# A change to a kernel

A Trainium2 kernel in raw Bass. Each change is traced through the code before it is run; then its result is given, and at the end why.

## The inputs

From the reference program:

~~~python
kernel_name = 'mk_early_fusion_embed_d1_tok_img768_r4_34a771'
~~~

The reference program's inputs, by name, type and shape:

~~~text
x: float32 [8, 3, 518, 518]
x_txt: int32 [8, 32]
L0_tok_conv_w: float32 [192, 3, 16, 16]
L0_tok_conv_b: float32 [192]
L0_tok_pos_table: float32 [1024, 192]
L0_txt_weight: float32 [192, 50257]
L0_attn_W_attn: float32 [192, 576]
L0_attn_b_attn: float32 [576]
L0_attn_P_q: float32 [192, 96]
L0_attn_P_k: float32 [192, 96]
L0_attn_P_v: float32 [192, 96]
L0_attn_W_back: float32 [96, 192]
L0_attn_W_proj: float32 [192, 192]
L0_attn_b_proj: float32 [192]
L0_ffn_w1: float32 [768, 192]
L0_ffn_g1: float32 [192]
L0_ffn_w2: float32 [192, 768]
L0_ffn_g2: float32 [768]
~~~

## The kernel

This version passes the check below. Parts that the changes do not touch are left out, as marked.

~~~python
from contextlib import ExitStack
import concourse.bass as bass
import numpy as np
from concourse import mybir
F32 = mybir.dt.float32
BF16 = mybir.dt.bfloat16
F16 = mybir.dt.float16
I32 = mybir.dt.int32
ALU = mybir.AluOpType
ACT = mybir.ActivationFunctionType
AX_X = mybir.AxisListType.X
P = 128
B, C_IN, IMG, PATCH = 8, 3, 518, 16
SIDE = IMG // PATCH
NPATCH = SIDE * SIDE
NTXT = 32
S = NPATCH + NTXT
D, DC, H = 192, 96, 12
HD = DC // H
DH = D // 2
DFF = 768
KC = C_IN * PATCH * PATCH
KT = KC // P
NT = NPATCH // P
NTT = NT + 1
GRP = 4
W = GRP * P
HALVES = NT // GRP
# ... lines 29 to 32 left out
MROW = 96
KALL = MROW + 4
EXP_SHIFT = 10.375
VW = HD + 1
VP = 3
TOK = B * S
CT = TOK // P
FT = DFF // P
UPW = DFF // 2
NEG = -1.0e30
MAGIC = 1.5 * 2.0 ** 23
LN_EPS, RMS_EPS, Q_EPS = 1e-5, 1e-6, 1e-5
PARTS_Q = (0, 1, 2, 0, 1, 0)
PARTS_K = (0, 0, 0, 1, 1, 2)
def s2_chunks(j):
    left = S - P * j
    n = -(-left // 512)
    w = -(-left // (n * 32)) * 32
    return [(c * w, min(w, left - c * w)) for c in range(n)]
ORDER = range(NT, -1, -1)
CHUNKS = [(j, a, w) for j in ORDER for a, w in s2_chunks(j)]
NS2 = len(CHUNKS)
DONE_AT = [max(n for n, c in enumerate(CHUNKS) if c[0] == j) + 1 for j in range(NTT)]
POFF = [sum(S - P * i for i in range(j)) for j in range(NTT)]
# ... lines 57 to 66 stand in the diff
DVE_CHUNKS = [n for n in range(NS2) if n not in POOL_CHUNKS]
def low_counts(n):
    back = 0 if n >= 0 else 1
    last = n + back * NS2
    return [sum(c <= last for c in chunks) - back * len(chunks) for chunks in (DVE_CHUNKS, POOL_CHUNKS)]
HEADS = B * H
CR = H * VW
# ... lines 74 to 82 stand in the diff
SINCE = (1, 3, 2)
NORM, QUANT = 7, 5
def early_fusion_kernel(nc, xT, idx, conv_w, conv_b, pos, emb, w_attn, p_q, p_k, p_v, w_back, w_proj, b_proj,
                        spread_rows, row_of_ones, w1, g1, w2, g2, out):
    q_dram = nc.dram_tensor("q_stacked", (B * DC, NPART, S), BF16, kind="Internal").ap()
    k_dram = nc.dram_tensor("k_stacked", (B * DC, NPART, S), BF16, kind="Internal").ap()
    v_dram = nc.dram_tensor("v_tiles", (B, H, P, NTT, VW, VP), BF16, kind="Internal").ap()
    c_dram = nc.dram_tensor("context", (HEADS, VW * VP, S), F32, kind="Internal").ap()
    h_dram = nc.dram_tensor("embedded", (B, S, D), F32, kind="Internal").ap()
    h2_dram = nc.dram_tensor("attended", (TOK, D), F32, kind="Internal").ap()
    with ExitStack() as ctx:
        def sb(name, shape, dt=F32):
            return ctx.enter_context(nc.sbuf_tensor(name, shape, dt))
        def sem(name):
            return ctx.enter_context(nc.semaphore(name))
        psum = ctx.enter_context(nc.psum_tensor("psum", [P, 8, 512], F32))
# ... lines 99 to 101 left out
        ones = sb("ones", [P, P])
        halfneg = sb("halfneg", [P, GRP])
        idx_sb = sb("idx_sb", [P, TXT_TILES], I32)
        txt = sb("txt", [P, TXT_TILES, D])
        convw = sb("convw", [P, KT, D])
        posb = sb("posb", [P, NT, D])
        convb = sb("convb", [P, D])
        wat = sb("wat", [DH, 6, D + 1])
        pqkv = sb("pqkv", [DH, 6, DC])
        wqkv = sb("wqkv", [DH + 1, 2, 3, DC])
        wbt = sb("wbt", [DH, 2, CR])
        wpj = sb("wpj", [DH, 2, D])
        wout = sb("wout", [CR + 1, D])
        w1f = sb("w1f", [DH, 2, DFF])
        w2f = sb("w2f", [P, FT, D])
        w1q = sb("w1q", [DH, 2, DFF], BF16)
        w2q = sb("w2q", [P, FT, D], BF16)
        g1b = sb("g1b", [P, D])
        g2b = sb("g2b", [P, DFF])
        wsum = sb("wsum", [P, 2])
        wscale = sb("wscale", [P, 2])
        winv = sb("winv", [P, 2])
        wdq = sb("wdq", [P, 2])
        shared = sb("shared", [P, SHARED])
        taken = [0]
        def region(shape, dt=F32):
# ... lines 128 to 130 left out
            assert taken[0] <= SHARED
# ... lines 132 to 140 left out
        hA = sb("hA", [P, RING2, GRP, D])
# ... lines 142 to 145 left out
        zA = sb("zA", [P, GRP, D])
        zT = sb("zT", [DH + 1, 2, W])
        split = sb("split", [DC, 2, 3, W], BF16)
        rest = sb("rest", [DC, 2, W])
        vA = sb("vA", [P, H, GRP, VW, VP], BF16)
        vrest = sb("vrest", [P, GRP, H, HD])
        qs = sb("qs", [P, RING3, S], BF16)
        ks = sb("ks", [P, RING3, S], BF16)
# ... lines 154 to 161 left out
        cx = region([RING2, VP, S])[0:CR]
        cxs = sb("cxs", [CR, S])
        sums = sb("sums", [HEADS, S])
        rsums = sb("rsums", [HEADS, S])
        spread = sb("spread", [HEADS, RING2, CR])
        cxn = sb("cxn", [CR + 1, S])
        hB = sb("hB", [P, RING2, NTT, D])
        taken[0] = 0
        hC = region([RING3, CGRP, D])
        gl = region([CGRP, DFF])
        uF = region([RING3, CGRP, DFF])
        oC = region([RING3, CGRP, D])
        uC = region([CGRP, D])
        tC = region([CGRP, D])
        sq = region([DFF])
        xqF = region([CGRP, DFF], BF16)
        x2T = region([CGRP, FT, P], BF16)
        xqC = region([CGRP, D], BF16)
        x1T = region([2, CGRP * P], BF16)[0:DH]
        bnC = sb("bnC", [P, CGRP, 6])
        mvC = sb("mvC", [P, CGRP, 2])
        nC = sb("nC", [P, NORM, CGRP])
        peak1, peak2 = sb("peak1", [P, CGRP]), sb("peak2", [P, CGRP])
        qC = sb("qC", [P, 2, QUANT, CGRP])
# ... lines 186 to 195 stand in the diff
        eps_added, rstd_ready = sem("eps_added"), sem("rstd_ready")
        z_ready, zT_done, zT_copied = sem("z_ready"), sem("zT_done"), sem("zT_copied")
        qk_done, v_done = sem("qk_done"), sem("v_done")
        hi_ready, rest_ready = sem("hi_ready"), sem("rest_ready")
        mid_ready, lo_ready = sem("mid_ready"), sem("lo_ready")
        vhi_ready, vrest_ready, vmid_ready, v_copied = (sem("vhi_ready"), sem("vrest_ready"), sem("vmid_ready"),
                                                        sem("v_copied"))
        h_stored = [sem("h_stored0"), sem("h_stored1")]
        qk_stored, v_stored = sem("qk_stored"), sem("v_stored")
        qkv_loaded = [sem(f"qkv_loaded{i}") for i in range(RING3)]
        s1_done, s1_read = sem("s1_done"), sem("s1_read")
        parts_step, parts_ready = sem("parts_step"), sem("parts_ready")
# ... lines 208 to 255 left out
        def low_part(eng, n, j, a, w):
            rows = P if j < NT else NTXT
            cols = slice(POFF[j] + a, POFF[j] + a + w)
            return eng.tensor_tensor(wlo[0:rows, cols], w32[0:rows, n % RING5, 0:w], whi[0:rows, cols], ALU.subtract)
        convP = [psum[:, i, 0:D] for i in range(RING2)]
        zTP = [psum[0:DH, 2 + a, :] for a in range(2)]
        qkP = [psum[0:DC, 4 + i, :] for i in range(2)]
        vP = psum[:, 6, 0:GRP * DC].rearrange("p (t c) -> p t c", t=GRP)
        s1P = [psum[:, 2 * i:2 * i + 2, :].rearrange("p a b -> p (a b)") for i in range(RING2)]
        s2P = [psum[:, 4 + i, :] for i in range(RING3)]
        avP = psum[0:96, 7, :]
        spreadP = [psum[0:CR, 4 + i, 0:S // 3] for i in range(RING3)]
        projP = [psum[:, i, 0:D] for i in range(RING3)]
        x1TP = psum[0:DH, 0, 0:CGRP * P].bitcast(BF16).rearrange("p (a t) -> p a t", a=2)
# ... lines 270 to 297 stand in the diff
                if b is None:
                    sp.wait_ge(h_ready, RING2 + NGRP * GRP + tiles)
                    for t in range(tiles):
                        for bb in range(GRP):
                            sp.dma_start(h_dram[GRP * t + bb, NPATCH:S, :],
                                         hA[NTXT * bb:NTXT * bb + NTXT, 0, t, :]).then_inc(h_stored[0], 16)
                else:
                    sp.wait_ge(h_ready, g * GRP + RING2 + tiles)
                    sp.dma_start(h_dram[bass.ds(b, 1), lo:hi, :].rearrange("a (t p) d -> (a p) t d", p=P),
                                 hA[:, half]).then_inc(h_stored[half], 16)
                sp.wait_ge(hi_ready, g * 2 + 2)
                sp.wait_ge(mid_ready, g * 2 + 2)
                sp.wait_ge(lo_ready, g * 2 + 2)
                for which, dram, parts in ((0, q_dram, PARTS_Q), (1, k_dram, PARTS_K)):
                    for slot in range(NPART):
# ... lines 313 to 316 left out
                        else:
                            sp.dma_start(dram[bass.ds(b * DC, DC), slot, lo:hi], src).then_inc(qk_stored, 16)
                sp.wait_ge(v_copied, g + 2)
                if b is None:
                    for t in range(tiles):
                        for bb in range(GRP):
                            sp.dma_start(v_dram[GRP * t + bb, :, 0:NTXT, NT].rearrange("h p c v -> p h (c v)"),
# ... lines 324 to 330 left out
                    g = b * HALVES + half
                    if prefetch:
                        sp.wait_ge(conv_done, g * GRP + GRP)
                        sp.dma_start(xt[:, half], xT[bass.ds(g + RING2, 1)].rearrange("a p k t -> (a p) k t")
                                     ).then_inc(x_loaded[half], 16)
                    store_group(g, b, half, GRP)
            with sp.Fori(0, B - 1) as b:
                batch_stores(b, True)
            batch_stores(B - 1, False)
            store_group(NGRP, None, 0, TXT_TILES)
            sp.wait_ge(h_stored[0], 16 * (1 + B + B))
# ... lines 342 to 347 stand in the diff
                                 ).then_inc(qkv_loaded[k], 16)
                v_head = v_dram.rearrange("b h p t c v -> (b h) p t (c v)")[bass.ds(seq, 1)]
                sp.dma_start(vs[:, k, 0:NT, :], v_head[:, :, 0:NT].rearrange("a p t c -> (a p) t c")
                             ).then_inc(qkv_loaded[k], 16)
                sp.dma_start(vs[0:NTXT, k, NT, :], v_head[:, 0:NTXT, NT].rearrange("a p c -> (a p) c")
                             ).then_inc(qkv_loaded[k], 16)
            for k in range(RING3):
                load_head(k, k)
            def head_io(seq, k, lap, first, last):
                sp.wait_ge(av_read, seq + 2)
                for r, (q0, w) in enumerate(RUNS):
# ... lines 359 to 366 left out
            def load_batch(b, k):
# ... lines 368 to 371 left out
                sp.dma_start(hB[:, k, 0:NT, :],
                             h_dram[bass.ds(b, 1), 0:NPATCH, :].rearrange("a (t p) d -> (a p) t d", p=P)
                             ).then_inc(batch_loaded[k], 16)
                sp.dma_start(hB[0:NTXT, k, NT, :], h_dram[bass.ds(b, 1), NPATCH:S, :].rearrange("a t d -> (a t) d")
                             ).then_inc(batch_loaded[k], 16)
            def store_batch(b, k, lap, more):
                sp.wait_ge(h2_ready, b * NTT + NTT + RING3)
                rows = b * S
                image = slice(rows, rows + NPATCH) if isinstance(b, int) else bass.ds(rows, NPATCH)
                text = slice(rows + NPATCH, rows + S) if isinstance(b, int) else bass.ds(rows + NPATCH, NTXT)
                sp.dma_start(h2_dram[image, :].rearrange("(t p) d -> p t d", p=P), hB[:, k, 0:NT, :]
                             ).then_inc(h2_stored[k], 16)
                sp.dma_start(h2_dram[text, :], hB[0:NTXT, k, NT, :]).then_inc(h2_stored[k], 16)
# ... lines 385 to 396 left out
            def load_group(rows, r):
                sp.dma_start(hC[:, r], h2_dram[rows, :].rearrange("(k p) d -> p k d", p=P)).then_inc(hC_loaded[r], 16)
            for g in range(RING3):
                load_group(slice(g * CGRP * P, (g + 1) * CGRP * P), g)
            def group_io(g, r, lap):
                sp.wait_ge(out_done, g * CGRP + 2 * CGRP)
                rows = slice(g * CGRP * P, (g + 1) * CGRP * P) if isinstance(g, int) else bass.ds(g * (CGRP * P), CGRP * P)
                sp.dma_start(out[rows, :].rearrange("(k p) d -> p k d", p=P), oC[:, r]).then_inc(out_stored[r], 16)
# ... lines 405 to 410 left out
        def _(pool):
# ... lines 412 to 419 left out
            nc.gpsimd.memset(ident[:], 0.0).then_inc(const_step, 1)
            nc.gpsimd.memset(identf[:], 0.0).then_inc(const_step, 1)
            nc.gpsimd.memset(tri[:], 0.0).then_inc(const_step, 1)
            nc.gpsimd.memset(halfneg[:], -0.5).then_inc(const_step, 1)
            pool.wait_ge(const_step, 4)
            nc.gpsimd.affine_select(out=ident[:], in_=ident[:], compare_op=ALU.not_equal, fill=1.0, base=0,
                                    pattern=[[-1, P]], channel_multiplier=1).then_inc(const_step, 1)
            nc.gpsimd.affine_select(out=identf[:], in_=identf[:], compare_op=ALU.not_equal, fill=1.0, base=0,
                                    pattern=[[-1, P]], channel_multiplier=1).then_inc(const_step, 1)
            nc.gpsimd.affine_select(out=tri[:], in_=tri[:], compare_op=ALU.is_ge, fill=NEG, base=0,
                                    pattern=[[1, P]], channel_multiplier=-1).then_inc(const_step, 1)
            pool.wait_ge(idx_loaded, 16)
            for t in range(TXT_TILES):
# ... lines 433 to 438 stand in the diff
                nc.gpsimd.tensor_scalar(veA[:, 0:tiles], mvA[:, 0:tiles, 1], LN_EPS, None, ALU.add
                                        ).then_inc(eps_added, 1)
                pool.wait_ge(eps_added, g + 1)
                nc.gpsimd.tensor_tensor(rsA[:, 0:tiles], veA[:, 0:tiles], halfneg[:, 0:tiles], ALU.pow
                                        ).then_inc(rstd_ready, 1)
            with pool.Fori(0, NGRP) as g:
                rstd_group(g, GRP)
            rstd_group(NGRP, TXT_TILES)
            def low_parts(seq, k, lap, first, last):
                for m, n in enumerate(POOL_CHUNKS):
                    j, a, w = CHUNKS[n]
# ... lines 450 to 452 left out
            def sum_parts(b, k, lap):
                pool.wait_ge(batch_loaded[k], lap * 64 + 64)
                pool.wait_ge(cxn_ready, b * 3 + 3)
                nc.gpsimd.tensor_tensor(cxs[:], cx[:, k, 0, :], cx[:, k, 1, :], ALU.add).then_inc(cxs_step, 1)
                pool.wait_ge(cxs_step, b * 2 + 1)
                nc.gpsimd.tensor_tensor(cxs[:], cxs[:], cx[:, k, 2, :], ALU.add).then_inc(cxs_step, 1)
# ... lines 459 to 461 left out
            def norm_group(g):
                def link(m, ins):
                    ins.then_inc(norm_step, 1)
                    pool.wait_ge(norm_step, g * NORM + m + 1)
# ... lines 466 to 468 left out
                link(0, nc.gpsimd.tensor_scalar(nC[:, 0], var, LN_EPS, None, ALU.add))
                link(1, nc.gpsimd.tensor_tensor(nC[:, 1], nC[:, 0], halfneg[:, 0:CGRP], ALU.pow))
                link(2, nc.gpsimd.tensor_tensor(nC[:, 2], var, nC[:, 1], ALU.mult))
                link(3, nc.gpsimd.tensor_tensor(nC[:, 3], nC[:, 2], nC[:, 1], ALU.mult))
                own_wait(pool)
                link(4, nc.gpsimd.tensor_scalar(nC[:, 4], nC[:, 3], RMS_EPS, None, ALU.add))
                link(5, nc.gpsimd.tensor_tensor(nC[:, 5], nC[:, 4], halfneg[:, 0:CGRP], ALU.pow))
                nc.gpsimd.tensor_tensor(nC[:, 6], nC[:, 5], nC[:, 1], ALU.mult).then_inc(norm_step, 1)
            def hidden_group(g, r, follows):
                for k in range(CGRP):
# ... lines 479 to 481 left out
                    nc.gpsimd.tensor_tensor(uF[:, r, k, :], gl[:, k, :], g2b[:], ALU.mult).then_inc(scaled, 1)
# ... lines 483 to 486 left out
                nc.gpsimd.tensor_scalar(meansq[:], sumsq[:], 1.0 / DFF, RMS_EPS, ALU.mult, ALU.add).then_inc(rms2_step, 1)
                pool.wait_ge(rms2_step, g * 2 + 1 + 2)
                nc.gpsimd.tensor_tensor(rms2[:, r], meansq[:], halfneg[:, 0:CGRP], ALU.pow).then_inc(rms2_step, 1)
            def norms(g, r, lap):
                if left(g):
                    g1, r1, lap1 = ahead(1, g, r, lap)
                    hidden_group(g1, r1, left(g) > 1)
# ... lines 494 to 497 left out
        def _(act):
            def group_a(g, tiles):
                cols = tiles * P
                act.wait_ge(zT_done, g + 2)
                act.wait_ge(v_done, g + 1)
                for a in range(2):
                    nc.scalar.copy(zT[0:DH, a, 0:cols], zTP[a][:, 0:cols]).then_inc(zT_copied, 1)
                act.wait_ge(qk_stored, g * (16 * 2 * NPART) + 16 * 2 * NPART)
                for which in range(2):
                    act.wait_ge(qk_done, g * 2 + which + 1)
                    nc.scalar.copy(split[:, which, 0, 0:cols], qkP[which][:, 0:cols]).then_inc(hi_ready, 1)
# ... lines 509 to 515 stand in the diff
            group_a(NGRP, TXT_TILES)
            def maxima_in(seq, k):
                act.wait_ge(maxT_done, seq * 2 + 1)
                nc.scalar.copy(qs[MROW:MROW + 3, k, 0:NPATCH], s1P[0][MROW:MROW + 3, :]).then_inc(maxT_in, 1)
                act.wait_ge(maxT_done, seq * 2 + 2)
                nc.scalar.copy(qs[MROW:MROW + 3, k, NPATCH:S], s1P[1][MROW:MROW + 3, 0:NTXT]).then_inc(maxT_in, 1)
            def av_out(seq, k, lap):
                act.wait_ge(av_step, seq * NTT + NTT + NTT)
                act.wait_ge(av_stored[k], lap * 48 + 48)
                nc.scalar.copy(av[:, k, :], avP).then_inc(av_read, 1)
            def exps(seq, k, lap, first, last):
                for n, (j, a, w) in enumerate(CHUNKS):
                    rows = P if j < NT else NTXT
# ... lines 529 to 533 left out
                    nc.scalar.activation(w32[0:rows, n % RING5, 0:w], s2P[n % RING3][0:rows, 0:w], ACT.Exp)
                    if a == 0:
                        act.wait_ge(av_step, seq * NTT + NT - j + 1)
                    nc.scalar.activation(whi[0:rows, cols], s2P[n % RING3][0:rows, 0:w], ACT.Exp).then_inc(exp_done, 1)
                    if n == AV_OUT_AT and not first:
                        av_out(seq - 1, (k - 1) % RING3, lap if k else lap - 1)
                    if n == MAXIMA_IN_AT and not last:
                        maxima_in(seq + 1, (k + 1) % RING3)
                if last:
                    av_out(seq, k, lap)
            act.wait_ge(weights_step, WEIGHT_STEPS)
# ... lines 545 to 569 left out
                    if left(g):
                        square(g + 1, k)
            hidden_group(0)
            for k in range(CGRP):
                square(0, k)
            stage_c(act, hidden_and_down)
        @block.vector
        def _(dve):
            count = [0]
            def link(ins):
                count[0] += 1
                ins.then_inc(weights_step, 1)
# ... lines 582 to 613 stand in the diff
                    if text:
                        if t == 0:
                            dve.wait_ge(gathered, 16 * TXT_TILES)
                            dve.wait_ge(h_stored[0], 16 * B + 16)
                        nc.vector.tensor_copy(hA[:, half, t, :], txt[:, t, :]).then_inc(h_ready, 1)
                    else:
                        if t == 0:
                            dve.wait_ge(h_stored[half], b * 16 + 16)
                        dve.wait_ge(conv_done, n0 + t + 1)
                        nc.vector.tensor_tensor(hA[:, half, t, :], convP[t % RING2], posb[:, half * GRP + t, :], ALU.add
                                                ).then_inc(h_ready, 1)
                for t in range(tiles):
                    dve.wait_ge(h_ready, n0 + t + 1 + RING2)
                    nc.vector.bn_stats(bnA[:, t, :], hA[:, half, t, :]).then_inc(stats_done, 1)
                for t in range(tiles):
                    dve.wait_ge(stats_done, n0 + t + 1)
                    own_wait(dve)
                    last = nc.vector.bn_aggr(mvA[:, t, :], bnA[:, t, :])
                last.then_inc(aggr_done, 1)
            def normalise_group(g, half, tiles):
                dve.wait_ge(rstd_ready, g + 1)
                dve.wait_ge(zT_done, g + 1)
                for t in range(tiles):
                    nc.vector.tensor_scalar(zA[:, t, :], hA[:, half, t, :], mvA[:, t, 0:1], rsA[:, t:t + 1],
                                            ALU.subtract, ALU.mult).then_inc(z_ready, 1)
            def split_group(g, tiles):
                cols = tiles * P
                for which in range(2):
# ... lines 642 to 644 left out
                    nc.vector.tensor_tensor(rest[:, which, 0:cols], qkP[which][:, 0:cols], hi, ALU.subtract
# ... lines 646 to 649 left out
                    nc.vector.tensor_tensor(lo, rest[:, which, 0:cols], mid, ALU.subtract).then_inc(lo_ready, 1)
                dve.wait_ge(vhi_ready, g + 1)
                nc.vector.tensor_tensor(vrest[:, 0:tiles], v_psum(tiles), v_part(0, tiles), ALU.subtract
# ... lines 653 to 656 left out
                nc.vector.tensor_tensor(v_part(2, tiles), vrest[:, 0:tiles], v_part(1, tiles), ALU.subtract
# ... lines 658 to 660 left out
                for half in range(HALVES):
                    g = b * HALVES + half
                    normalise_group(g, half, GRP)
                    embed_group(b + half, 1 - half, GRP, False)
                    split_group(g, GRP)
            for g in range(NGRP - HALVES, NGRP):
                half = g % HALVES
                normalise_group(g, half, GRP)
                if g < NGRP - 1:
                    embed_group(B - 1, 1 - half, GRP, False)
                else:
                    embed_group(B, 0, TXT_TILES, True)
# ... lines 673 to 678 stand in the diff
                    rows = P if i < NT else NTXT
                    col = i + (k0 > 0)
                    dve.wait_ge(s1_done, seq * NS1 + u + 1)
                    nc.vector.tensor_reduce(nmax[0:rows, col:col + 1], s1P[u % RING2][0:rows, 0:w], AX_X, ALU.max,
                                            negate=True).then_inc(s1_read, 1)
            def split_maxima(seq):
                dve.wait_ge(s1_read, seq * NS1 + NS1 + RING2)
                nc.vector.tensor_tensor(nmax[0:NTXT, NT:NTT], nmax[0:NTXT, NT:NTT], nmax[0:NTXT, NTT:NTT + 1], ALU.min
                                        ).then_inc(parts_step, 1)
                dve.wait_ge(parts_step, seq * 4 + 1)
                nc.vector.tensor_copy(nmparts[:, :, 0], nmax[:, 0:NTT]).then_inc(parts_step, 1)
                dve.wait_ge(parts_step, seq * 4 + 2)
                nc.vector.tensor_tensor(nmrest[:], nmax[:, 0:NTT], nmparts[:, :, 0], ALU.subtract).then_inc(parts_step, 1)
# ... lines 692 to 694 left out
                nc.vector.tensor_tensor(nmparts[:, :, 2], nmrest[:], nmparts[:, :, 1], ALU.subtract
                                        ).then_inc(parts_ready, 1)
            def weights_and_maxima(seq, k, lap, first, last):
                for n in range(NS2 + 1):
                    uses = S1_AFTER.get(n, ())
                    if not last:
# ... lines 701 to 710 left out
            def normalise(b, k, lap):
                dve.wait_ge(cxs_step, b * 2 + 2)
                for c in range(3):
# ... lines 714 to 718 left out
                    nc.vector.tensor_tensor(cxn[0:CR, cols], cxs[:, cols], spreadP[c], ALU.mult).then_inc(cxn_ready, 1)
                for t in range(NTT):
                    n = b * NTT + t
                    rows = P if t < NT else NTXT
                    dve.wait_ge(proj_done, n + 1 + NTT)
                    nc.vector.tensor_tensor(hB[0:rows, k, t, :], projP[t % RING3][0:rows], hB[0:rows, k, t, :], ALU.add
                                            ).then_inc(h2_ready, 1)
            dve.wait_ge(sums_loaded, 16)
            nc.vector.reciprocal(rsums[:], sums[:]).then_inc(rsums_ready, 1)
# ... lines 728 to 731 left out
            def centre_group(g, r, lap):
# ... lines 733 to 735 left out
                for k in range(CGRP):
                    dve.wait_ge(statsC_done, g * CGRP + k + 1)
                    own_wait(dve)
                    last = nc.vector.bn_aggr(mvC[:, k, :], bnC[:, k, :])
                last.then_inc(aggrC_done, 1)
                dve.wait_ge(aggrC_done, g + 1)
                for k in range(CGRP):
                    nc.vector.scalar_tensor_tensor(out=uC[:, k, :], in0=hC[:, r, k, :], scalar=mvC[:, k, 0:1], in1=g1b[:],
                                                   op0=ALU.subtract, op1=ALU.mult).then_inc(centred, 1)
                for k in range(CGRP):
                    dve.wait_ge(centred, g * CGRP + k + 1)
                    nc.vector.tensor_reduce(peak1[:, k:k + 1], uC[:, k, :], AX_X, ALU.max, apply_absolute_value=True
                                            ).then_inc(peak1_done, 1)
            def scales(g, which, peak, factor):
                q = qC[:, which]
                def link(m, ins):
                    ins.then_inc(quant_step[which], 1)
                    dve.wait_ge(quant_step[which], g * QUANT + m + 1)
                link(0, nc.vector.tensor_tensor(q[:, 0], peak, factor, ALU.mult))
                link(1, nc.vector.tensor_scalar(q[:, 1], q[:, 0], Q_EPS, None, ALU.max))
                link(2, nc.vector.reciprocal(q[:, 2], q[:, 1]))
                link(3, nc.vector.scalar_tensor_tensor(out=q[:, 3], in0=q[:, 2], scalar=127.0, in1=factor,
                                                       op0=ALU.mult, op1=ALU.mult))
                nc.vector.tensor_scalar(q[:, 4], q[:, 1], wdq[:, which:which + 1], None, ALU.mult
                                        ).then_inc(quant_step[which], 1)
            def integers_of_tokens(g):
# ... lines 762 to 764 left out
                for k in range(CGRP):
                    nc.vector.tensor_scalar(tC[:, k, :], uC[:, k, :], qC[:, 0, 3, k:k + 1], MAGIC, ALU.mult, ALU.add
                                            ).then_inc(shifted1, 1)
                dve.wait_ge(x1T_done, g + 1)
                for k in range(CGRP):
                    dve.wait_ge(shifted1, g * CGRP + k + 1)
                    nc.vector.tensor_scalar(xqC[:, k, :], tC[:, k, :], MAGIC, None, ALU.subtract).then_inc(ints1, 1)
            def integers_of_hidden(g, r):
# ... lines 773 to 775 left out
                for k in range(CGRP):
                    nc.vector.tensor_scalar(uF[:, r, k, :], uF[:, r, k, :], qC[:, 1, 3, k:k + 1], MAGIC, ALU.mult, ALU.add
                                            ).then_inc(shifted2, 1)
                for k in range(CGRP):
                    dve.wait_ge(shifted2, g * CGRP + k + 1)
                    dve.wait_ge(x2T_done, g * CGRP + k + 1)
                    nc.vector.tensor_scalar(xqF[:, k, :], uF[:, r, k, :], MAGIC, None, ALU.subtract).then_inc(ints2, 1)
            def output_group(g, r, lap):
                dve.wait_ge(out_stored[r], lap * 16 + 16)
                dve.wait_ge(quant_step[1], g * QUANT + QUANT)
                for k in range(CGRP):
                    dve.wait_ge(down_done, g * CGRP + max(k + 1, 2))
                    nc.vector.scalar_tensor_tensor(out=oC[:, r, k, :], in0=downP[k], scalar=qC[:, 1, 4, k:k + 1],
                                                   in1=hC[:, r, k, :], op0=ALU.mult, op1=ALU.add).then_inc(out_done, 1)
            def peaks_of_hidden(g, r):
                for k in range(CGRP):
                    dve.wait_ge(scaled, g * CGRP + k + 1 + CGRP)
                    nc.vector.tensor_reduce(peak2[:, k:k + 1], uF[:, r, k, :], AX_X, ALU.max, apply_absolute_value=True
# ... lines 794 to 797 left out
                integers_of_hidden(g, r)
                if left(g) > 1:
                    centre_group(*ahead(2, g, r, lap))
                if left(g):
                    peaks_of_hidden(g + 1, (r + 1) % RING3)
                output_group(g, r, lap)
            centre_group(0, 0, 0)
            integers_of_tokens(0)
            centre_group(1, 1, 0)
            peaks_of_hidden(0, 0)
            stage_c(dve, quantise)
# ... lines 809 to 827 stand in the diff
                for t in tiles:
                    pe.wait_ge(h_ready, n0 + t + 1)
                    for k in range(KT):
                        last = mm(convP[t % RING2], xt[:, half, k, t * P:t * P + P], convw[:, k, :],
                                  start=k == 0, stop=k == KT - 1)
                    last.then_inc(conv_done, 1)
            def qkv_group(g, tiles, following=None):
                n0 = g * GRP
                pe.wait_ge(zT_copied, g * 2 + 2)
                for t in range(tiles):
                    pe.wait_ge(z_ready, n0 + t + 1)
                    for a in range(2):
                        last = nc.tensor.transpose(zTP[a][:, t * P:t * P + P], zA[:, t, a * DH:a * DH + DH], identf[:])
                last.then_inc(zT_done, 1)
# ... lines 842 to 845 left out
                for which in range(2):
                    pe.wait_ge(rest_ready, g * 2 + which + 1)
                    for a in range(2):
                        last = mm(qkP[which][:, 0:cols], wqkv[0:DH + a, a, which, :], zT[0:DH + a, a, 0:cols],
                                  start=a == 0, stop=a == 1)
                    last.then_inc(qk_done, 1)
                pe.wait_ge(v_copied, g + 1)
                for t in range(tiles):
                    for a in range(2):
                        last = mm(vP[:, t, :], zT[0:DH + a, a, t * P:t * P + P], wqkv[0:DH + a, a, 2, :],
                                  start=a == 0, stop=a == 1)
                last.then_inc(v_done, 1)
            def convolve_and_qkv(g, following):
# ... lines 859 to 864 stand in the diff
                    convolve_and_qkv(g, (g + 1, 1 - half, b + half))
# ... lines 866 to 871 stand in the diff
                place = s1P[u % RING2]
                pe.wait_ge(s1_read, seq * NS1 + u + 1)
                if u < RING2:
                    pe.wait_ge(maxT_in, seq * 2 + u + 1)
                if rows < P:
                    own_wait(pe)
                diag = P * i - k0 if i < NT or k0 else None
                for c in range(0, w, 512):
                    cw = min(512, w - c)
                    last = mm(place[0:rows, c:c + cw], qs[0:MROW, par, P * i:P * i + rows],
                              ks[0:MROW, par, k0 + c:k0 + c + cw], start=True, stop=True, skip_group_check=True)
                    if diag is not None and c <= diag < c + cw:
                        last = mm(place[0:rows, diag:diag + rows], tri[0:rows, 0:rows], ident[0:rows, 0:rows],
                                  start=False, stop=True, skip_group_check=True)
                last.then_inc(s1_done, 1)
            def maxima_as_rows(seq):
                pe.wait_ge(parts_ready, seq + 1)
                for t in range(NT):
                    last = mm(s1P[0][MROW:MROW + 3, P * t:P * t + P], nmparts[:, t, :], ident[:], start=True, stop=True)
                last.then_inc(maxT_done, 1)
                mm(s1P[1][MROW:MROW + 3, 0:NTXT], nmparts[0:NTXT, NT, :], ident[0:NTXT, 0:NTXT], start=True, stop=True
                   ).then_inc(maxT_done, 1)
            def times_v(seq, k, j):
# ... lines 895 to 897 left out
                keys = P if j < NT else NTXT
                if j == NT:
                    pe.wait_ge(av_read, seq + 1)
                    own_wait(pe)
                for r, (q0, w) in enumerate(RUNS):
# ... lines 903 to 907 left out
                    for part in (whi, wlo):
                        last = mm(avP[32 * r:32 * r + VW * VP, lo - q0:w], vs[0:keys, k, j, :], part[0:keys, cols],
                                  start=opening and part is whi, stop=True, skip_group_check=True)
                return last
            def scores_and_products(seq, k, lap, first, last):
                nxt = (k + 1) % RING3
                pe.wait_ge(maxT_in, seq * 2 + 2 + 2)
                if not last:
                    pe.wait_ge(qkv_loaded[nxt], (lap + (k + 1) // RING3) * 64 + 64)
                for n, (j, a, w) in enumerate(CHUNKS):
                    keys = P if j < NT else NTXT
# ... lines 919 to 922 left out
                    done = mm(place[0:keys, 0:w], ks[0:KALL, k, P * j:P * j + keys],
                              qs[0:KALL, k, P * j + a:P * j + a + w], start=True, stop=True, skip_group_check=True)
                    if a == 0:
                        done = mm(place[0:keys, 0:keys], ident[0:keys, 0:keys], tri[0:keys, 0:keys],
                                  start=False, stop=True, skip_group_check=True)
                    done.then_inc(s2_done, 1)
                    if not last:
                        for u in S1_AFTER.get(n, ()):
# ... lines 931 to 933 left out
                    if not first:
                        for jj in BEHIND_AFTER.get(n, ()):
                            times_v(seq - 1, (k - 1) % RING3, jj).then_inc(av_step, 1)
                    for jj in AV_AFTER.get(n, ()):
                        times_v(seq, k, jj).then_inc(av_step, 1)
                if last:
                    for jj in (1, 0):
                        times_v(seq, k, jj).then_inc(av_step, 1)
# ... lines 942 to 946 left out
            def project(b, k, lap):
                pe.wait_ge(batch_loaded[k], lap * 64 + 64)
                for c in range(3):
                    n = b * 3 + c
                    pe.wait_ge(cxn_ready, n + 1)
                    mm(spreadP[c], spread[:, k, :], rsums[:, c * (S // 3):(c + 1) * (S // 3)], start=True, stop=True
                       ).then_inc(spread_done, 1)
                pe.wait_ge(cxn_ready, b * 3 + 3 + 3)
                for t in range(NTT):
                    n = b * NTT + t
                    rows = P if t < NT else NTXT
                    pe.wait_ge(h2_ready, n + 1)
                    mm(projP[t % RING3][0:rows], cxn[:, P * t:P * t + rows], wout[:], start=True, stop=True
# ... lines 960 to 965 left out
            def up_group(g):
                pe.wait_ge(x1T_copied, g + 1)
                for k in range(CGRP):
                    pe.wait_ge(ints1, g * CGRP + k + 1)
                    for a in range(2):
                        last = nc.tensor.transpose(x1TP[:, a, k * P:k * P + P], xqC[:, k, a * DH:a * DH + DH], ident[:])
                last.then_inc(x1T_done, 1)
                pe.wait_ge(x1T_copied, g + 2)
                for k in range(CGRP):
                    pe.wait_ge(gelu_done, g * CGRP + k + 1 - SINCE[k] + CGRP)
                    for half in range(2):
                        for a in range(2):
                            last = mm(upP[TWO_PLACES[k]][:, half, :], x1T[:, a, k * P:k * P + P],
                                      w1q[:, a, half * UPW:half * UPW + UPW], start=a == 0, stop=a == 1)
                    last.then_inc(up_done, 1)
            def down_tile(g, k):
# ... lines 982 to 989 left out
                for f in range(FT):
                    last = mm(downP[k], x2T[:, k, f, :], w2q[:, f, :], start=f == 0, stop=f == FT - 1)
                last.then_inc(down_done, 1)
            def up_and_down(g, r, lap):
                if left(g):
                    up_group(g + 1)
                for k in range(CGRP):
# ... lines 997 to 999 left out
                    for f in range(FT):
                        last = nc.tensor.transpose(x2TP[TWO_PLACES[k]][:, f, :], xqF[:, k, f * P:f * P + P], ident[:])
                    last.then_inc(x2T_done, 1)
# ... lines 1003 to 1007 left out
def kernel(**inputs):
    import concourse.bacc as bacc
    from concourse.bass_utils import run_bass_kernel_spmd
    a = {name: np.asarray(value) for name, value in inputs.items()}
    def tiles(x, rows):
        return np.ascontiguousarray(x.reshape(x.shape[0] // rows, rows, -1).transpose(1, 0, 2))
# ... lines 1014 to 1017 left out
    w_back = np.zeros((D, H, VW), np.float32)
    w_back[:, :, 0:HD] = a["L0_attn_W_back"].T.reshape(D, H, HD)
# ... lines 1020 to 1023 left out
    spread_rows = np.ascontiguousarray(spread_rows.reshape(HEADS, B, CR).transpose(1, 0, 2))
    arrays = {
        "xT": np.ascontiguousarray(patches.transpose(2, 1, 0, 3)),
        "idx": np.ascontiguousarray(a["x_txt"].reshape(TXT_TILES, P).T),
        "conv_w": tiles(a["L0_tok_conv_w"].reshape(D, KC).T, P),
        "conv_b": a["L0_tok_conv_b"],
        "pos": tiles(a["L0_tok_pos_table"][pos_ids], P),
        "emb": np.ascontiguousarray(a["L0_txt_weight"].T),
        "w_attn": tiles(np.concatenate([a["L0_attn_W_attn"].T, a["L0_attn_b_attn"][:, None]], axis=1), DH),
        "p_q": tiles(a["L0_attn_P_q"], DH),
        "p_k": tiles(a["L0_attn_P_k"], DH),
        "p_v": tiles(a["L0_attn_P_v"], DH),
        "w_back": tiles(w_back.reshape(D, CR), DH),
        "w_proj": tiles(a["L0_attn_W_proj"], DH),
        "b_proj": a["L0_attn_b_proj"].reshape(1, D),
        "spread_rows": spread_rows,
        "row_of_ones": np.ones((1, S), np.float32),
        "w1": tiles(a["L0_ffn_w1"].T, DH),
        "g1": a["L0_ffn_g1"],
        "w2": tiles(a["L0_ffn_w2"].T, P),
        "g2": a["L0_ffn_g2"],
# ... lines 1045 to 1048 left out
    args.append(nc.dram_tensor("out_tokens", (TOK, D), F32, kind="ExternalOutput").ap())
    early_fusion_kernel(nc, *args)
    r = run_bass_kernel_spmd(nc, [{f"in_{name}": x for name, x in arrays.items()}], core_ids=[0])
    return r.results[0]["out_tokens"].reshape(B, S, D)
# ... lines 1053 to 1055 left out
    at = np.searchsorted(boundaries, frac, side="right")
    return (at[:, None] * SIDE + at).reshape(-1)
~~~

## The check

Each version is built for the chip and then run in the instruction-level simulator with its race detector on. The run must end, and the outputs must be finite and agree with the reference within bounds. A version can fail by a data race, a semaphore race, a deadlock, NaN or inf, wrong values, a read of memory that it has not written, or a refusal by the build. The simulator fills memory that was never written with NaN and refuses most reads of bytes that still belong to an earlier tile.

## Change 1, to the kernel above

~~~diff
--- before.py
+++ after.py
@@ -57,10 +57,10 @@
 PCOLS = POFF[NT] + NTXT
 S1_USES = [(i, 0, P * (i + 1)) for i in range(NT)] + [(NT, 0, NPATCH), (NT, NPATCH, NTXT)]
 NS1 = len(S1_USES)
-S1_AFTER = {0: (0, 1), 1: (2,), 2: (3,), 3: (4,), 5: (5,), 6: (6,), 8: (7,), 10: (8, 9)}
-BEHIND_AFTER = {0: (1,), 2: (0,)}
-AV_AFTER = {5: (8, 7, 6), 7: (5,), 9: (4,), 11: (3,), 14: (2,)}
-AV_OUT_AT = 3
+S1_AFTER = {1: (0, 1), 2: (2,), 3: (3,), 4: (4,), 5: (5,), 7: (6,), 8: (7,), 10: (8, 9)}
+BEHIND_AFTER = {2: (1,), 3: (0,)}
+AV_AFTER = {7: (8, 7, 6, 5), 9: (4,), 11: (3,), 14: (2,)}
+AV_OUT_AT = 4
 MAXIMA_IN_AT = 13
 RUNS = [(0, 512), (512, 512), (NPATCH, NTXT)]
 POOL_CHUNKS = [n for n in range(NS2) if n % 2 == 0 and 0 < n < NS2 - 1]
@@ -74,9 +74,11 @@
 RING2, RING3, RING5 = 2, 3, 5
 SHARED = RING2 * KT * W + RING5 * 512 + PCOLS + RING2 * VP * S
 CONSTANTS = 7
-NSETUP = 15
-SUM_STEPS = 13 + NT + 2
-WEIGHT_STEPS = SUM_STEPS + 16
+FILLED = CONSTANTS + 6
+FOLD_LOADS, EMBED_LOADS, LATE_LOADS = 6, 3, 6
+FOLD_STEPS = 7 + NT + 7
+SUM_STEPS = FOLD_STEPS + 2
+WEIGHT_STEPS = SUM_STEPS + 9
 CGRP = 3
 CG = CT // CGRP
 TWO_PLACES = (0, 1, 0)
@@ -186,10 +188,10 @@
         sumsq, meansq = sb("sumsq", [P, CGRP]), sb("meansq", [P, CGRP])
         rms2 = sb("rms2", [P, RING3, CGRP])
         idx_loaded, gathered = sem("idx_loaded"), sem("gathered")
-        setup_loaded = sem("setup_loaded")
+        fold_loaded, embed_loaded, late_loaded = sem("fold_loaded"), sem("embed_loaded"), sem("late_loaded")
         const_step = sem("const_step")
         weights_step = sem("weights_step")
-        folded = sem("folded")
+        folded, wsum_done = sem("folded"), sem("wsum_done")
         x_loaded = [sem("x_loaded0"), sem("x_loaded1")]
         conv_done, h_ready = sem("conv_done"), sem("h_ready")
         stats_done, aggr_done = sem("stats_done"), sem("aggr_done")
@@ -270,28 +272,28 @@
         upP = [psum[:, 1 + 2 * i:3 + 2 * i, 0:UPW] for i in range(RING2)]
         x2TP = [psum[:, 5 + i, 0:FT * P // 2].bitcast(BF16).rearrange("p (f t) -> p f t", f=FT) for i in range(RING2)]
         downP = [psum[:, 7, 0:D], psum[:, 7, D:2 * D], psum[:, 1, 0:D]]
-        foldP = [psum[0:DH + 1, a, 0:3 * DC].rearrange("p (m c) -> p m c", m=3) for a in range(2)]
-        woutP = psum[0:CR, 2, 0:D]
-        wsumP = psum[:, 3, 0:2]
+        foldP = [psum[0:DH + 1, 4 + a, 0:3 * DC].rearrange("p (m c) -> p m c", m=3) for a in range(2)]
+        woutP = psum[0:CR, 6, 0:D]
+        wsumP = psum[:, 6, 0:2]
         @block.sync
         def _(sp):
             sp.dma_start(idx_sb[:], idx).then_inc(idx_loaded, 16)
-            sp.dma_start(wat[:], w_attn).then_inc(setup_loaded, 16)
-            sp.dma_start(pqkv[:, 0:2, :], p_q).then_inc(setup_loaded, 16)
-            sp.dma_start(pqkv[:, 2:4, :], p_k).then_inc(setup_loaded, 16)
-            sp.dma_start(pqkv[:, 4:6, :], p_v).then_inc(setup_loaded, 16)
-            sp.dma_start(convw[:], conv_w).then_inc(setup_loaded, 16)
+            sp.dma_start(wat[:], w_attn).then_inc(fold_loaded, 16)
+            sp.dma_start(pqkv[:, 0:2, :], p_q).then_inc(fold_loaded, 16)
+            sp.dma_start(pqkv[:, 2:4, :], p_k).then_inc(fold_loaded, 16)
+            sp.dma_start(pqkv[:, 4:6, :], p_v).then_inc(fold_loaded, 16)
+            sp.dma_start(wbt[:], w_back).then_inc(fold_loaded, 16)
+            sp.dma_start(wpj[:], w_proj).then_inc(fold_loaded, 16)
+            sp.dma_start(convw[:], conv_w).then_inc(embed_loaded, 16)
             sp.dma_start(xt[:, 0], xT[0]).then_inc(x_loaded[0], 16)
-            sp.dma_start(posb[:], pos).then_inc(setup_loaded, 16)
-            sp.dma_start(convb[:], conv_b.partition_broadcast(P)).then_inc(setup_loaded, 16)
-            sp.dma_start(g1b[:], g1.partition_broadcast(P)).then_inc(setup_loaded, 16)
-            sp.dma_start(g2b[:], g2.partition_broadcast(P)).then_inc(setup_loaded, 16)
-            sp.dma_start(wbt[:], w_back).then_inc(setup_loaded, 16)
-            sp.dma_start(wpj[:], w_proj).then_inc(setup_loaded, 16)
-            sp.dma_start(wout[CR:CR + 1, :], b_proj).then_inc(setup_loaded, 16)
-            sp.dma_start(cxn[CR:CR + 1, :], row_of_ones).then_inc(setup_loaded, 16)
-            sp.dma_start(w1f[:], w1).then_inc(setup_loaded, 16)
-            sp.dma_start(w2f[:], w2).then_inc(setup_loaded, 16)
+            sp.dma_start(posb[:], pos).then_inc(embed_loaded, 16)
+            sp.dma_start(convb[:], conv_b.partition_broadcast(P)).then_inc(embed_loaded, 16)
+            sp.dma_start(g1b[:], g1.partition_broadcast(P)).then_inc(late_loaded, 16)
+            sp.dma_start(g2b[:], g2.partition_broadcast(P)).then_inc(late_loaded, 16)
+            sp.dma_start(wout[CR:CR + 1, :], b_proj).then_inc(late_loaded, 16)
+            sp.dma_start(cxn[CR:CR + 1, :], row_of_ones).then_inc(late_loaded, 16)
+            sp.dma_start(w1f[:], w1).then_inc(late_loaded, 16)
+            sp.dma_start(w2f[:], w2).then_inc(late_loaded, 16)
             sp.dma_start(xt[:, 1], xT[1]).then_inc(x_loaded[1], 16)
             def store_group(g, b, half, tiles):
                 lo, hi = half * W, half * W + W
@@ -342,6 +344,7 @@
             sp.wait_ge(h_stored[1], 16 * (1 + B))
             sp.wait_ge(qk_stored, 16 * 2 * NPART * (1 + NGRP + 1))
             sp.wait_ge(v_stored, 16 * (1 + NGRP + B))
+            sp.wait_ge(const_step, FILLED)
             def load_head(seq, k):
                 for ring, dram in ((qs, q_dram), (ks, k_dram)):
                     sp.dma_start(ring[0:KROWS, k, :], dram[bass.ds(seq * HD, HD)].rearrange("r s t -> (r s) t")
@@ -433,6 +436,11 @@
                 nc.gpsimd.indirect_dma_start(out=txt[:, t, :], out_offset=None, in_=emb,
                                              in_offset=bass.IndirectOffsetOnAxis(ap=idx_sb[:, t:t + 1], axis=0)
                                              ).then_inc(gathered, 16)
+            for n, (ap, value) in enumerate(((qs[32:64], 0.0), (qs[64:MROW], 0.0), (qs[MROW:P], EXP_SHIFT),
+                                             (ks[32:64], 0.0), (ks[64:MROW], 0.0), (ks[MROW:P], 1.0))):
+                pool.wait_ge(const_step, CONSTANTS + n)
+                nc.gpsimd.memset(ap, value).then_inc(const_step, 1)
+            pool.wait_ge(const_step, FILLED)
             def rstd_group(g, tiles):
                 pool.wait_ge(aggr_done, g + 1)
                 own_wait(pool)
@@ -509,7 +517,7 @@
                 act.wait_ge(v_done, g + 2)
                 act.wait_ge(v_stored, g * 16 + 16)
                 nc.scalar.copy(v_part(0, tiles), v_psum(tiles)).then_inc(vhi_ready, 1)
-            act.wait_ge(weights_step, WEIGHT_STEPS)
+            act.wait_ge(weights_step, FOLD_STEPS)
             group_a(0, GRP)
             with act.Fori(1, NGRP) as g:
                 group_a(g, GRP)
@@ -582,32 +590,18 @@
                 dve.wait_ge(weights_step, count[0])
             for ap, value in ((ones[:], 1.0), (zT[DH:DH + 1, 1, :], 1.0), (vA[:, :, :, HD, 0], 1.0),
                               (vA[:, :, :, HD, 1], 0.0), (vA[:, :, :, HD, 2], 0.0), (psum[:, 7, :], 0.0),
-                              (qs[32:64], 0.0), (qs[64:MROW], 0.0), (qs[MROW:P], EXP_SHIFT),
-                              (ks[32:64], 0.0), (ks[64:MROW], 0.0), (ks[MROW:P], 1.0),
                               (nmax[:], 0.0)):
                 link(nc.vector.memset(ap, value))
-            dve.wait_ge(setup_loaded, 16 * NSETUP)
+            dve.wait_ge(embed_loaded, 16 * EMBED_LOADS)
             for t in range(NT):
                 link(nc.vector.tensor_tensor(posb[:, t, :], posb[:, t, :], convb[:], ALU.add))
-            link(nc.vector.tensor_reduce(wsum[0:DH, 0:1], w1f[:].rearrange("p a f -> p (a f)"), AX_X, ALU.add,
-                                         apply_absolute_value=True))
-            link(nc.vector.tensor_reduce(wsum[:, 1:2], w2f[:].rearrange("p a f -> p (a f)"), AX_X, ALU.add,
-                                         apply_absolute_value=True))
-            assert count[0] == SUM_STEPS
             dve.wait_ge(folded, 1)
             for m in range(3):
                 factor = HD ** -0.5 if m == 0 else 1.0
                 for a in range(2):
                     link(nc.vector.tensor_scalar(wqkv[0:DH + a, a, m, :], foldP[a][0:DH + a, m, :], factor, None, ALU.mult))
             link(nc.vector.tensor_copy(wout[0:CR, :], woutP))
-            link(nc.vector.tensor_scalar(wscale[:], wsumP, 1.0 / (D * DFF), Q_EPS, ALU.mult, ALU.max))
-            link(nc.vector.reciprocal(winv[:], wscale[:]))
-            link(nc.vector.tensor_scalar(wdq[:], wscale[:], 1.0 / 127.0, None, ALU.mult))
-            for n, (wf, wq, rows) in enumerate(((w1f, w1q, DH), (w2f, w2q, P))):
-                link(nc.vector.tensor_scalar(wf[:], wf[:], winv[0:rows, n:n + 1], 1.0, ALU.mult, ALU.min))
-                link(nc.vector.tensor_scalar(wf[:], wf[:], -1.0, MAGIC, ALU.max, ALU.add))
-                link(nc.vector.tensor_scalar(wq[:], wf[:], MAGIC, None, ALU.subtract))
-            assert count[0] == WEIGHT_STEPS
+            assert count[0] == FOLD_STEPS
             def embed_group(b, half, tiles, text):
                 n0 = (b * HALVES + half) * GRP
                 for t in range(tiles):
@@ -673,6 +667,21 @@
                 split_group(g, GRP)
             normalise_group(NGRP, 0, TXT_TILES)
             split_group(NGRP, TXT_TILES)
+            dve.wait_ge(late_loaded, 16 * LATE_LOADS)
+            link(nc.vector.tensor_reduce(wsum[0:DH, 0:1], w1f[:].rearrange("p a f -> p (a f)"), AX_X, ALU.add,
+                                         apply_absolute_value=True))
+            link(nc.vector.tensor_reduce(wsum[:, 1:2], w2f[:].rearrange("p a f -> p (a f)"), AX_X, ALU.add,
+                                         apply_absolute_value=True))
+            assert count[0] == SUM_STEPS
+            dve.wait_ge(wsum_done, 1)
+            link(nc.vector.tensor_scalar(wscale[:], wsumP, 1.0 / (D * DFF), Q_EPS, ALU.mult, ALU.max))
+            link(nc.vector.reciprocal(winv[:], wscale[:]))
+            link(nc.vector.tensor_scalar(wdq[:], wscale[:], 1.0 / 127.0, None, ALU.mult))
+            for n, (wf, wq, rows) in enumerate(((w1f, w1q, DH), (w2f, w2q, P))):
+                link(nc.vector.tensor_scalar(wf[:], wf[:], winv[0:rows, n:n + 1], 1.0, ALU.mult, ALU.min))
+                link(nc.vector.tensor_scalar(wf[:], wf[:], -1.0, MAGIC, ALU.max, ALU.add))
+                link(nc.vector.tensor_scalar(wq[:], wf[:], MAGIC, None, ALU.subtract))
+            assert count[0] == WEIGHT_STEPS
             def maxima(seq, uses):
                 for u in uses:
                     i, k0, w = S1_USES[u]
@@ -809,19 +818,16 @@
         @block.tensor
         def _(pe):
             mm = nc.tensor.matmul
-            pe.wait_ge(setup_loaded, 16 * NSETUP)
+            pe.wait_ge(fold_loaded, 16 * FOLD_LOADS)
             for a in range(2):
                 for m in range(3):
                     for jj in range(2):
                         mm(foldP[a][0:DH + a, m, :], wat[:, 2 * m + jj, a * DH:a * DH + DH + a], pqkv[:, 2 * m + jj, :],
                            start=jj == 0, stop=jj == 1)
             for jj in range(2):
-                mm(woutP, wbt[:, jj, :], wpj[:, jj, :], start=jj == 0, stop=jj == 1)
-            pe.wait_ge(weights_step, SUM_STEPS)
-            mm(wsumP[:, 0:1], ones[0:DH, :], wsum[0:DH, 0:1], start=True, stop=True)
-            mm(wsumP[:, 1:2], ones[:], wsum[:, 1:2], start=True, stop=True).then_inc(folded, 1)
-            pe.wait_ge(weights_step, WEIGHT_STEPS)
-            pe.wait_ge(const_step, CONSTANTS)
+                last = mm(woutP, wbt[:, jj, :], wpj[:, jj, :], start=jj == 0, stop=jj == 1)
+            last.then_inc(folded, 1)
+            pe.wait_ge(embed_loaded, 16 * EMBED_LOADS)
             def convolve_tiles(g, half, lap, tiles):
                 n0 = g * GRP
                 pe.wait_ge(x_loaded[half], lap * 16 + 16)
@@ -859,6 +865,8 @@
                 convolve_tiles(*following, range(GRP - 1))
                 qkv_group(g, GRP, following)
             convolve_tiles(0, 0, 0, range(GRP))
+            pe.wait_ge(const_step, CONSTANTS)
+            pe.wait_ge(weights_step, FOLD_STEPS)
             with pe.Fori(0, B - 1) as b:
                 for half in range(HALVES):
                     g = b * HALVES + half
@@ -866,6 +874,10 @@
             convolve_and_qkv(NGRP - HALVES, (NGRP - 1, 1, B - 1))
             qkv_group(NGRP - 1, GRP)
             qkv_group(NGRP, TXT_TILES)
+            pe.wait_ge(weights_step, SUM_STEPS)
+            mm(wsumP[:, 0:1], ones[0:DH, :], wsum[0:DH, 0:1], start=True, stop=True)
+            mm(wsumP[:, 1:2], ones[:], wsum[:, 1:2], start=True, stop=True).then_inc(wsum_done, 1)
+            pe.wait_ge(weights_step, WEIGHT_STEPS)
             def row_scores(seq, par, u):
                 i, k0, w = S1_USES[u]
                 rows = P if i < NT else NTXT
~~~

### Trace

1. The hunks in order.
 - Schedule: `S1_AFTER`, `BEHIND_AFTER`, `AV_AFTER`, `AV_OUT_AT`; PE, ACT and DVE order in the attention loop.
 - Constants: `FILLED`, `FOLD_LOADS`/`EMBED_LOADS`/`LATE_LOADS`, `FOLD_STEPS`, `SUM_STEPS`, `WEIGHT_STEPS`.
 - Semaphores: `setup_loaded` becomes three; `wsum_done` is added.
 - PSUM: `foldP` to banks 4, 5; `woutP` and `wsumP` to bank 6. SP setup loads are regrouped.
 - SP waits `const_step, FILLED` before `load_head`.
 - Pool does the six `qs`/`ks` memsets.
 - ACT waits only `FOLD_STEPS` before `group_a`.
 - DVE loses the memsets and moves weight quantisation after the last `split_group`.
 - PE: fold, then first convolution, then waits; `wsum` matmuls after the last `qkv_group`.

2. Constants. NPATCH = 1024, S = 1056, NT = 8, NTT = 9. `fold_loaded` gets `wat`, three `pqkv`, `wbt`, `wpj`: 6. `embed_loaded` gets `convw`, `posb`, `convb`: 3. `late_loaded` gets `g1b`, `g2b`, a `wout` row, a `cxn` row, `w1f`, `w2f`: 6. Each wait asks for the full total (96, 48, 96), so no partial count can satisfy it. The Trainium skill's DMA page says that only the full increment of 16 means the data has landed, and here all of them are required.

3. DVE links. Remaining memsets: `ones`, `zT`, three `vA`, `psum`, `nmax` = 7; plus NT = 8 `posb` adds; plus 6 `wqkv` and 1 `wout` = 7. The sum is 22 = `FOLD_STEPS`. Two reductions give 24 = `SUM_STEPS`; 3 + 6 give 33 = `WEIGHT_STEPS`. All three asserts hold.

4. Start-up deadlock? PE waits 96 on `fold_loaded`, issues the folds, and increments `folded` on the last `woutP` matmul. DVE waits `embed_loaded` and `folded`, both independent of the convolution. PE then convolves group 0: tiles 0 and 1 use the two initial `h_ready` credits that the +RING2 offsets imply (where they are issued is left out); tile 2 needs `h_ready` 3, that is DVE's first embed. DVE reaches it after its 22 links, none of which waits on a convolution. PE waits `FOLD_STEPS` only after group 0. No cycle.

5. Are PSUM banks shared during that overlap? DVE reads banks 4, 5 and 6 while PE writes `convP` in banks 0 and 1. Matmuls complete in program order, so `folded` covers all fold matmuls. The next PE writer of banks 4 to 6 is `qkv_group`, behind `pe.wait_ge(weights_step, FOLD_STEPS)`. DVE's memset of bank 7 is inside the 22 links too. The groups within `foldP` banks run one after another, each finished before the next `start`, so clearing bits costs nothing.

6. Does anything in group 0's convolution need a removed wait? It reads `xt` (`x_loaded` waited) and `convw` (`embed_loaded` waited on PE). `identf` is first used by the transposes, after `const_step, CONSTANTS`. `wqkv` and the ones row of `zT` are behind `FOLD_STEPS`. ACT's first writes to `vA` are behind the same count, so the three `vA` memsets come earlier.

7. `qs`/`ks` fills on Pool. The four memsets and three selects give 7 = `CONSTANTS`; n = 0 waits 7, n = 5 waits 12, the last brings 13 = `FILLED`. Starts 32, 64, 96 are SBUF rows, legal for GpSimd. Does a DMA into `qs[0:KROWS]` race with the zeros? `sp.wait_ge(const_step, FILLED)` stands before the first `load_head`. What of ACT's write of `qs[MROW:MROW+3]`? It needs `maxT_done`, hence maxima, hence PE scores on loaded heads, hence SP past `FILLED`. The first head's `qkv_loaded` wait is left out, but the chain through the loads is the only source of those scores. PE's wait on 7 is also safe: increments 8 onward start only after Pool sees 7.

8. Moved `wsum`. Bank 6 was last `vP`. Could PE overwrite it while ACT or DVE still reads? `pe.wait_ge(weights_step, SUM_STEPS)` needs two DVE reductions that follow `split_group(NGRP)`; that group waits `vhi_ready, g + 1` = all ACT copies, and its `vrest` subtraction is the last PSUM reader. The wait between `vrest` and its consumer is left out; the dependent chain to `v_part(2)` precedes the reductions. DVE then waits `wsum_done`, reads `wsumP`, and PE waits 33 before scores reuse the banks. DVE's need of PE's `wsum` comes after PE finishes all qkv work, so no loop forms.

9. Readers of late loads. `g1b` is read by DVE after its own `late_loaded` wait. `cxn`'s ones row and `wout`'s bias row are read by PE after `WEIGHT_STEPS`, which follows that wait. `g2b` is read by Pool on `gl`, produced by ACT after `act.wait_ge(weights_step, WEIGHT_STEPS)`, still present after the `exps` definition. `w1q`, `w2q` follow the same count.

10. Attention schedule. The chunks are j8:0, j7:1, j6:2, j5:3, j4:4-5, j3:6-7, j2:8-9, j1:10-11, j0:12-14; NS2 = 15. AV order per head is 8,7,6,5 at n=7, 4 at 9, 3 at 11, 2 at 14, then 1 and 0 of the previous head at 2 and 3. All nine appear in order, and the tail `(1, 0)` serves the last head. `S1_AFTER` covers uses 0 to 9 in order.

11. Does ACT block PE? ACT at n=4 runs `av_out(seq-1)`, which needs all nine `av_step`s; PE issues the ninth after s2 chunk 3. Chunk 3 needs only exponentials of earlier chunks under the three-place ring. ACT publishes exp 4 before `av_out`. PE's j=8 at n=7 waits `av_read, seq + 1`, met by that copy, with s2 chunks 0 to 7 already issued. `avP` is therefore not restarted before it is read. ACT's `a == 0` wait for j=1 (n=10) and j=0 (n=12) needs BEHIND products from n=2 and 3: issued long before. For j=2 at n=8 it needs the previous head's n=14.

12. PE against DVE. Use u waits for the read of u-2: u=2 at n=2 needs DVE index 1; u=6 at 7 needs index 4; u=9 at 10 needs index 8. Low parts by those indices concern chunks whose s2 is already issued. AV needs chunk 3 at n=7, 5 at 9, 7 at 11, 9 at 14, all earlier chunks. DVE uses the same `S1_AFTER` table, so both sides stay aligned. The prior head's last low parts, needed at n=2 and 3, belong to DVE's and Pool's previous iteration. The exact lines of `weights_and_maxima` and of PE's low-part waits are left out.

13. Weighing. No fault shows. The riskiest new access is the `wsumP` write into bank 6 after `vP`, closed by `pe.wait_ge(weights_step, SUM_STEPS)`; the next is the `qs`/`ks` fill, closed by `sp.wait_ge(const_step, FILLED)`. The residual doubt is in left-out waits of the attention loop. The forecast is a pass.

Verdict before the run: it passes the check (chance of passing: 88 in 100).

### Result

The version passed the check.

## Why change 1 passed

A near version failed with a data race:

~~~text
RaceCondition: Serialization hazard (Pool instruction with Q7 core 0 writing SBUF partitions 96-111 then Pool instruction with Q7 core 6 writing SBUF partitions 96-111): the earlier instruction is Pool instruction #20 and engine Pool is only synchronized with Pool instructions through #19 when the current instruction issues; two Q7 cores both reading, or both writing, the same 16 SBUF partitions at the same time can corrupt data and hang the Pool engine (seen on trn2 hardware). Make the Pool engine wait for the earlier instruction's completion before it issues the current one.
Earlier instruction:
[cut]
~~~

From that version to this one:

~~~diff
--- before.py
+++ after.py
@@ -441,4 +441,5 @@
                 pool.wait_ge(const_step, CONSTANTS + n)
                 nc.gpsimd.memset(ap, value).then_inc(const_step, 1)
+            pool.wait_ge(const_step, FILLED)
             def rstd_group(g, tiles):
                 pool.wait_ge(aggr_done, g + 1)
~~~

The easiest place to break was the hand-over from the new Pool fills to `rstd_group`. The last fill, `ks[MROW:P]`, starts at partition 96, so Q7 core 0 writes 96-111. `rstd_group` works on `veA`, `mvA` and `rsA`, whose declarations are left out, and on `halfneg`, which is [P, GRP]; on a tile that starts at partition 0, core 6 serves 96-111. Its `pool.wait_ge(aggr_done, g + 1)` concerns DVE and orders nothing against that fill; `own_wait(pool)` is a helper whose body is left out. What orders it is `pool.wait_ge(const_step, FILLED)`, met only by the thirteenth increment, the last fill's own.

The near version differs by that line alone. Its message has instruction #20 with core 0 writing 96-111, Pool synchronized only through #19, then core 6 writing 96-111. The in-loop wait for the sixth fill covers the fifth, not the sixth; #20 is therefore likely `ks[MROW:P]`, and the later instruction likely the `veA` add. The part of the message that is shown does not name them.

The deciding rule is the message's: two Q7 cores must not both read or both write the same 16 partitions unsynchronized. The Trainium skill's GPSIMD page supplies the ground, that consecutive Pool instructions are not a barrier between cores. Before the change these fills ran on DVE, so no start-96 Pool fill of `qs` or `ks` preceded `rstd_group`.

On a chip. No chip run of this version is shown, and a pass in the simulator leaves that open.

The trace in hindsight. The forecast was right. Step 7 is the nearest to the deciding place: it counts 7 to 13 and closes the fill against the SP loads and the ACT row writes, but does not examine the Pool instruction after the last fill or cite Pool's own wait on `FILLED`. The riskiest access named in step 13, `wsumP`, is closed soundly; the near failure lay in the access it named next, the `qs`/`ks` fill. Step 13 is false where it says that this fill is closed by `sp.wait_ge(const_step, FILLED)`: the near version has that line too and still races, because Pool's own wait on `FILLED` is needed as well. Recounted: 22, 24 and 33 links; 6, 3 and 6 loads; 15 chunks. Steps 4, 7, 8, 11 and 12 leaned partly on left-out lines (the initial `h_ready` credits, the first `qkv_loaded` wait, the `vrest` wait, PE's ring and low-part waits); the pass settles those doubts for the simulator.

To carry over. When fills move to Pool with start partitions other than 0, check that Pool waits for the last fill's own completion before its next instruction on a differently started range, since a different Q7 core may serve the same 16 partitions.
